# A change to a kernel

A Trainium2 kernel in Tile. Each change is traced through the code before it is run; then its result is given, and at the end why.

## The inputs

From the reference program:

~~~python
kernel_name = 'mk_perceiver_d1_seqx_r2_65d88d'
~~~

The reference program's inputs, by name, type and shape:

~~~text
x: float32 [1, 512, 512]
ctx_1024: float32 [1, 8192, 512]
L0_xattn_Wq: float32 [512, 1024]
L0_xattn_bq: float32 [1024]
L0_xattn_Wk: float32 [512, 1024]
L0_xattn_bk: float32 [1024]
L0_xattn_Wv: float32 [512, 1024]
L0_xattn_bv: float32 [1024]
L0_xattn_Wo: float32 [1024, 512]
L0_xattn_bo: float32 [512]
L0_attn_norm1_w: float32 [512]
L0_attn_norm2_w: float32 [512]
L0_attn_in_proj_w: float32 [2048, 512]
L0_attn_conv_w: float32 [1024, 1, 4]
L0_attn_conv_b: float32 [1024]
L0_attn_x_proj_w: float32 [64, 1024]
L0_attn_dt_proj_w: float32 [1024, 32]
L0_attn_dt_proj_b: float32 [1024]
L0_attn_A_log: float32 [1024, 16]
L0_attn_D: float32 [1024]
L0_attn_out_proj_w: float32 [512, 1024]
L0_attn_w1: float32 [2048, 512]
L0_attn_w3: float32 [2048, 512]
L0_attn_w2: float32 [512, 2048]
L0_ffn_router_w: float32 [16, 512]
L0_ffn_gate_up_w: float32 [16, 512, 1024]
L0_ffn_down_w: float32 [16, 512, 512]
L0_ffn_shared_gate_w: float32 [1024, 512]
L0_ffn_shared_up_w: float32 [1024, 512]
L0_ffn_shared_down_w: float32 [512, 1024]
~~~

## The kernel

This version passes the check below. Parts that the changes do not touch are left out, as marked.

~~~python
from contextlib import ExitStack
import concourse.bass as bass
import concourse.tile as tile
from concourse import mybir
from concourse.masks import make_identity
from concourse._compat import with_exitstack
F16 = mybir.dt.float16
F32 = mybir.dt.float32
AF = mybir.ActivationFunctionType
ALU = mybir.AluOpType
AX = mybir.AxisListType
PSUM = bass.MemoryType.PSUM
DRAM = bass.MemoryType.DRAM
P = 128
NQ = 512
DM = 512
NC4 = DM // P
NPAIR = 8
CH = 512
NCH = 8192 // CH
NT = CH // P
WS = 16.0
WF = 64.0
# ... lines 24 to 29 stand in the diff
    const = ctx.enter_context(tc.tile_pool(name="const", bufs=1))
    scr = ctx.enter_context(tc.tile_pool(name="scr", bufs=1, space=DRAM))
    ident = const.tile([P, P], F32, name="ident")
    make_identity(nc, ident)
    x_sb = const.tile([P, 4, DM], F32, name="x_sb")
    oT = const.tile([P, 2, NPAIR, NQ], F16, name="oT", tag="big16")
# ... lines 36 to 44 stand in the diff
    }
    y_d = scr.tile([(16 + NOV) * P, DM], F32, name="y_d")
    xd_d = scr.tile([(16 + NOV) * P, 2 * DM], F16, name="xd_d")
    def norm_stats(pool, src, tag):
        st = pool.tile([P, 4, 6], F32, name=f"st_{tag}", tag="st")
        mv = pool.tile([P, 4, 2], F32, name=f"mv_{tag}", tag="mv")
        for i in range(4):
            nc.vector.bn_stats(st[:, i, :], src[:, i, :])
            nc.vector.bn_aggr(mv[:, i, :], st[:, i, :])
        return mv
    def layernorm(pool, dst, src, tag, eps=1e-5):
        mv = norm_stats(pool, src, tag)
        rs = pool.tile([P, 4], F32, name=f"rs_{tag}", tag="rs")
        nc.vector.tensor_scalar(rs, mv[:, :, 1], eps, None, ALU.add)
        nc.scalar.activation(rs, rs, AF.Sqrt)
        nc.vector.reciprocal(rs, rs)
        for i in range(4):
            nc.vector.tensor_scalar(
                dst[:, i, :], src[:, i, :], mv[:, i, 0:1], rs[:, i : i + 1], ALU.subtract, ALU.mult
            )
    def rmsnorm(pool, dst, src, tag, eps=1e-6):
        mv = norm_stats(pool, src, tag)
        ms = pool.tile([P, 4], F32, name=f"ms_{tag}", tag="ms")
        nc.vector.tensor_mul(ms, mv[:, :, 0], mv[:, :, 0])
        nc.vector.tensor_add(ms, ms, mv[:, :, 1])
        nc.vector.tensor_scalar(ms, ms, eps, None, ALU.add)
        nc.scalar.activation(ms, ms, AF.Sqrt)
        nc.vector.reciprocal(ms, ms)
        for i in range(4):
            nc.vector.tensor_scalar(dst[:, i, :], src[:, i, :], ms[:, i : i + 1], None, ALU.mult)
    def transpose_split(psp, tag, src, hi, lo, scale=None, full=None):
        for d in range(NC4):
            pt = psp.tile([P, NQ], F32, name=f"pt_{tag}", tag=tag)
            for i in range(4):
                nc.tensor.transpose(pt[:, i * P : (i + 1) * P], src[:, i, d * P : (d + 1) * P], ident)
            if scale is None:
                nc.scalar.copy(hi[:, d, :], pt)
                nc.vector.tensor_tensor(lo[:, d, :], pt, hi[:, d, :], ALU.subtract)
                if full is not None:
                    nc.scalar.copy(full[:, d, :], pt)
            else:
                sc = scale[:, d : d + 1]
                nc.scalar.activation(hi[:, d, :], pt, AF.Copy, scale=sc)
                nc.vector.scalar_tensor_tensor(lo[:, d, :], pt, sc, hi[:, d, :], ALU.mult, ALU.subtract)
    def split_dve(hi, lo, src):
        nc.vector.tensor_copy(hi, src)
        nc.vector.tensor_tensor(lo, src, hi, ALU.subtract)
    nc.scalar.preload_act_table_set("natural_log_exp_and_others")
    late, attn = ExitStack(), ExitStack()
# ... lines 94 to 122 stand in the diff
    bq_sb = sb1.tile([P, NPAIR], F32, name="bq_sb")
    bk_sb = sb1.tile([P, NPAIR], F32, name="bk_sb")
    bv_sb = L.tile([P, NPAIR], F32, name="bv_sb")
    nc.sync.dma_start(bq_sb, a["bq"])
# ... lines 127 to 144 stand in the diff
        nc.sync.dma_start(bo_bc, a["bo"].to_broadcast((P, DM)))
        for i in range(4):
            nc.gpsimd.tensor_tensor(x_sb[:, i, :], x_sb[:, i, :], bo_bc, ALU.add)
    def mm3(ps, wh, wl, xh, xl, n, start=True, stop=True):
        for i in range(n):
# ... lines 150 to 171 stand in the diff
            u = sb3.tile([P, 2, 2, CH], F16, name="ctxc", tag="phl" if c % 2 else "ctxc", bufs=4)
            t.append(u)
            f = sb2.tile([P, 2, CH], F32, name="cf", tag="p32", bufs=4)
            nc.sync.dma_start(f, a["ctx"][c][:, j : j + 2])
            if j:
                nc.vector.tensor_copy(u[:, 0], f)
            else:
                nc.scalar.copy(u[:, 0], f)
            nc.vector.tensor_tensor(u[:, 1], f, u[:, 0], ALU.subtract)
            nc.sync.dma_start(ctx_d[c][:, j // 2], u)
        return t
    def ctx_load(c):
        t = []
        for j in range(2):
            u = sb3.tile([P, 2, 2, CH], F16, name="ctxc", tag="ctxc", bufs=4)
            nc.sync.dma_start(u, ctx_d[c][:, j])
            t.append(u)
        return t
    def kproj_units(p, c, ct, w, ks):
        wh, wl = w
        ps = ps_j.tile([P, CH], F32, name="psk", tag="pj")
        for i in range(NC4):
            nc.tensor.matmul(ps, lhsT=wh[:, i, :], rhs=ct[i // 2][:, 0, i % 2, :], start=i == 0, stop=False)
# ... lines 195 to 216 stand in the diff
            sl = slice((2 * j + t) * P, (2 * j + t + 1) * P)
            for i in range(NC4):
                nc.tensor.matmul(ps[:, t, :], lhsT=ct[i // 2][:, 0, i % 2, sl], rhs=wh[:, i, :], start=i == 0, stop=False)
# ... lines 220 to 257 stand in the diff
            nc.sync.dma_start(
# ... lines 259 to 376 stand in the diff
                    u = next(side[0], None)
# ... lines 378 to 459 stand in the diff
        for k in range(16 + NOV):
            nc.sync.dma_start(xd_d[k * P : (k + 1) * P, :], zero)
            if k >= 16 + MOV:
                nc.sync.dma_start(y_d[k * P : (k + 1) * P, :], zero.bitcast(F32))
            if k % 4 == 3 or k == 15 + NOV:
                yield
        for name in mlp_d:
            for i, dst in enumerate(mlp_d[name]):
                f = sb2.tile([P, 1024], F32, name="mpf", tag="wst", bufs=1)
                nc.sync.dma_start(f, a[name][:, i])
                yield
                for h in range(2):
                    sl = slice(h * 512, h * 512 + 512)
                    hl = sb2.tile([P, 2, 512], F16, name="mph", tag="t2k", bufs=2)
                    nc.vector.tensor_scalar(hl[:, 0], f[:, sl], WF, None, ALU.mult)
                    nc.vector.scalar_tensor_tensor(hl[:, 1], f[:, sl], WF, hl[:, 0], ALU.mult, ALU.subtract)
                    nc.sync.dma_start(dst[:, :, sl], hl)
# ... lines 477 to 550 stand in the diff
    for _ in tl:
        pass
def tail(tc, a, out, const, scr, ident, x_sb, mlp_d, oT, y_d, xd_d, psums):
    nc = tc.nc
    IW = 1.0 / WF
    H = 256
    I32 = mybir.dt.int32
    U32 = mybir.dt.uint32
    ps_s, ps_o, ps_j = psums
    oTh, oTl = oT[:, 0], oT[:, 1]
    es, M = ExitStack(), ExitStack()
    def pool(st, name, side):
        return st.enter_context(tc.tile_pool(name=name, bufs=1, side=side, reuse_waits="tile"))
    T, F = pool(es, "T", "left"), pool(es, "F", "left")
    m1, m2 = pool(M, "m1", "left"), pool(M, "m2", "left")
    def acc(i):
        if i < 3:
            return ps_s.tile([P, DM], F32, name=f"acc{i}", tag="pss")
        return ps_o.tile([P, DM], F32, name="acc3", tag="po")
    def lnexp():
        tc.keep_in_program_order(nc.scalar.preload_act_table_set("natural_log_exp_and_others"))
    def rsqrt(out_, t, n, tag):
        nc.scalar.activation(out_, t, AF.Ln)
        nc.scalar.activation(out_, out_, AF.Exp, scale=-0.5)
        w = T.tile([P, n], F32, name=f"nw_{tag}", tag=f"nwt{n}", bufs=2)
        nc.vector.tensor_mul(w, out_, out_)
        nc.vector.tensor_mul(w, w, t)
        nc.vector.tensor_scalar(w, w, -0.5, 1.5, ALU.mult, ALU.add)
        nc.vector.tensor_mul(out_, out_, w)
    def stats(src, n, tag):
        st = T.tile([P, n, 6], F32, name=f"st_{tag}", tag=f"st{n}", bufs=2)
        mv = T.tile([P, n, 2], F32, name=f"mv_{tag}", tag=f"mv{n}", bufs=2)
        for i in range(n):
            nc.vector.bn_stats(st[:, i, :], src[:, i, :])
            nc.vector.bn_aggr(mv[:, i, :], st[:, i, :])
        return mv
    def small(n, name):
        return T.tile([P, n], F32, name=name, tag=f"sm{n}", bufs=6)
    def transposeT(src, hi, lo, scale=None):
        for dd in (0, 2):
            pt = ps_j.tile([P, 2, H], F32, name="pt", tag="pj")
            for d in range(2):
                for i in range(2):
                    nc.tensor.transpose(
                        pt[:, d, i * P : (i + 1) * P], src[:, i, (dd + d) * P : (dd + d + 1) * P], ident
                    )
            if scale is None:
                nc.scalar.copy(hi[:, dd : dd + 2, :], pt)
                nc.vector.tensor_tensor(lo[:, dd : dd + 2, :], pt, hi[:, dd : dd + 2, :], ALU.subtract)
            else:
                for d in range(2):
                    sc = scale[:, dd + d : dd + d + 1]
                    nc.scalar.activation(hi[:, dd + d, :], pt[:, d], AF.Copy, scale=sc)
                    nc.vector.scalar_tensor_tensor(
                        lo[:, dd + d, :], pt[:, d], sc, hi[:, dd + d, :], ALU.mult, ALU.subtract
                    )
    def mm_block(ps, w, j, xh, xl, first=True):
        wr = w.rearrange("p x (b d m) -> p x b d m", b=2, d=NC4)
        for i in range(NC4):
            nc.tensor.matmul(ps, lhsT=wr[:, 0, j, i, :], rhs=xh[:, i, :], start=i == 0, stop=False)
            nc.tensor.matmul(ps, lhsT=wr[:, 0, j, i, :], rhs=xl[:, i, :], start=False, stop=False)
            nc.tensor.matmul(ps, lhsT=wr[:, 1, j, i, :], rhs=xh[:, i, :], start=False, stop=i == NC4 - 1)
    def mm_down(ps, xh, xl, w, j, start, stop):
        wh, wl = w[:, 0, j * 512 : j * 512 + 512], w[:, 1, j * 512 : j * 512 + 512]
        nc.tensor.matmul(ps, lhsT=xh, rhs=wh, start=start, stop=False)
        nc.tensor.matmul(ps, lhsT=xh, rhs=wl, start=False, stop=False)
        nc.tensor.matmul(ps, lhsT=xl, rhs=wh, start=False, stop=stop)
    nw = T.tile([P, 2, NC4], F32, name="nw")
    nc.sync.dma_start(nw[:, 0], a["nw1"])
    nc.sync.dma_start(nw[:, 1], a["nw2"])
# ... lines 621 to 626 left out
    nc.scalar.activation(Av, Av, AF.Exp)
    nc.vector.tensor_scalar(Av, Av, -1.0, None, ALU.mult)
# ... lines 629 to 633 left out
    nc.scalar.activation(xpw[:, 0], xpf, AF.Copy, scale=WF)
    nc.vector.scalar_tensor_tensor(xpw[:, 1], xpf, WF, xpw[:, 0], ALU.mult, ALU.subtract)
# ... lines 636 to 640 left out
    for h in range(2):
        sl = slice(h * 512, h * 512 + 512)
        dtf = m2.tile([32, 512], F32, name="dtf", tag="w2k", bufs=5)
        nc.sync.dma_start(dtf, a["dtw"][:, sl])
        nc.scalar.activation(dtw[0:32, sl], dtf, AF.Copy, scale=WF)
        nc.vector.scalar_tensor_tensor(dtw[64:96, sl], dtf, WF, dtw[0:32, sl], ALU.mult, ALU.subtract)
        dbf = m2.tile([1, 512], F32, name="dbf", tag="w2k", bufs=5)
        nc.sync.dma_start(dbf, a["dtb"][:, sl])
        dbh = m2.tile([1, 2, 512], F16, name="dbh", tag="w2k", bufs=5)
        nc.scalar.activation(dbh[:, 0], dbf, AF.Copy, scale=WF)
        nc.vector.scalar_tensor_tensor(dbh[:, 1], dbf, WF, dbh[:, 0], ALU.mult, ALU.subtract)
        nc.sync.dma_start(dtw[96:97, sl], dbh[:, 0])
        nc.sync.dma_start(dtw[97:98, sl], dbh[:, 1])
    nc.scalar.copy(dtw[32:64], dtw[0:32])
    u_sb = T.tile([P, 4, DM], F32, name="u_sb")
# ... lines 656 to 660 left out
    bc_d = [scr.tile([32, H], F32, name=f"bc_d{s}") for s in range(2)]
    def wload(n, i):
        w = F.tile([P, 2, 1024], F16, name="wpm", tag="wpm", bufs=5)
        nc.sync.dma_start(w, mlp_d[n][i])
# ... lines 665 to 667 left out
    def prep(s):
        ts_ = slice(2 * s, 2 * s + 2)
        cols = slice(s * H, s * H + H)
        mv = stats(x_sb[:, ts_, :], 2, f"l1{s}")
        v1, r1, v2, r2 = (small(2, f"{n}{s}") for n in ("v1", "r1", "v2", "r2"))
        nc.vector.tensor_scalar(v1, mv[:, :, 1], 1e-5, None, ALU.add)
# ... lines 674 to 676 left out
        nc.vector.tensor_scalar(v2, v2, 1e-6, None, ALU.add)
        rsqrt(r2, v2, 2, f"b{s}")
        nc.vector.tensor_mul(r2, r2, r1)
        h = F.tile([P, 2, DM], F32, name="h", tag="h", bufs=1)
        for i in range(2):
            nc.vector.tensor_scalar(
                h[:, i], x_sb[:, 2 * s + i], mv[:, i, 0:1], r2[:, i : i + 1], ALU.subtract, ALU.mult
            )
        for i in range(2):
            nc.vector.tensor_scalar(
                u_sb[:, 2 * s + i], x_sb[:, 2 * s + i], mv[:, i, 0:1], r1[:, i : i + 1], ALU.subtract, ALU.mult
            )
        hp = m2.tile([P, 2, NC4, H], F16, name="hT", bufs=2)
        hT[s] = hp
        transposeT(h, hp[:, 0], hp[:, 1], scale=nw[:, 0])
        yield
        xs = m2.tile([P, 2, 8, H], F16, name="xs")
        xcs = []
        def silu_split(s, i, src):
            for j in range(2):
                e = 2 * i + j
                nc.scalar.activation(xin[s][:, e], src[:, j], AF.Silu, bias=cb[:, e : e + 1])
                nc.scalar.activation(xs[:, 0, e, :], src[:, j], AF.Silu, bias=cb[:, e : e + 1])
            es_ = slice(2 * i, 2 * i + 2)
            nc.vector.tensor_tensor(xs[:, 1, es_, :], xin[s][:, es_], xs[:, 0, es_, :], ALU.subtract)
        for i in range(4):
            wi = wload("inp", i)
            ps = ps_j.tile([P, 2, H], F32, name="pxz", tag="pj")
            for j in range(2):
                mm_block(ps[:, j, :], wi, j, hp[:, 0], hp[:, 1])
# ... lines 707 to 748 left out
        nc.scalar.activation(xd, psd, AF.Copy, scale=IW)
# ... lines 750 to 758 left out
        for nq in range(4):
# ... lines 760 to 764 left out
    def delta(s, q):
# ... lines 766 to 771 left out
        rl = w2("rl")
        nc.scalar.activation(ex, pd, AF.Abs, scale=IW)
        nc.scalar.activation(rl, pd, AF.Relu, scale=IW)
        nc.scalar.activation(ex, ex, AF.Exp, scale=-1.0)
# ... lines 776 to 788 left out
        nc.scalar.activation(zs, pz, AF.Silu, scale=IW)
# ... lines 790 to 792 left out
    def scan(s, b):
        q, j = b // 2, b % 2
        if j == 0:
            dlu[s, q].append(ps_s.tile([P, 2, H], F32, name="py", tag="pss"))
        dl, du, zs, py = dlu[s, q]
        for nq in range(4):
# ... lines 799 to 818 left out
        dl, du, zs, py = dlu.pop((s, q))
# ... lines 820 to 823 left out
    def outproj(s, yT, h2, fill=None):
        wout = [wload("outp", i) for i in range(4)]
        for i in range(2):
            px = ps_j.tile([P, DM], F32, name="px", tag="pj")
            for k in range(8):
                sl = slice(i * P, (i + 1) * P)
# ... lines 830 to 833 left out
        ms, rr = small(2, f"ms{s}"), small(2, f"rr{s}")
# ... lines 835 to 845 left out
    def ffn(s, h2, names, pm):
        nf = len(mlp_d[names[0]])
        for f2 in range(nf):
            wg, wu, wd = (wload(n, f2) for n in names)
            pg = ps_j.tile([P, 2, H], F32, name="pg", tag="pj")
            pu = ps_j.tile([P, 2, H], F32, name="pu", tag="pj")
# ... lines 852 to 855 left out
            g = F2.tile([P, 2, H], F32, name="g32", bufs=2)
            nc.scalar.activation(g, pg, AF.Silu, scale=IW)
            nc.vector.scalar_tensor_tensor(g, pu, IW, g, ALU.mult, ALU.mult)
            gg = F2.tile([P, 2, 2, H], F16, name="gg", bufs=2)
# ... lines 860 to 862 left out
            for i in range(2):
                sl = slice(i * P, (i + 1) * P)
# ... lines 865 to 876 left out
    def ln2(s, xT, fill=lambda: None):
# ... lines 878 to 890 left out
        pl = ps_j.tile([P, 2, 16], F32, name="plg", tag="pj")
        for i in range(2):
            sl = slice(i * P, (i + 1) * P)
# ... lines 894 to 903 left out
        return F2.tile([P, 2, NC4, H], F16, name="h2", bufs=2)
    def wo_proj(s):
        w = [wload("Wo", i) for i in range(4)]
        for i in range(2 * s, 2 * s + 2):
            px = ps_j.tile([P, DM], F32, name="pwo", tag="pj")
            sl = slice(i * P, (i + 1) * P)
# ... lines 910 to 913 left out
    for _ in wo_proj(0):
        yield False
    for _ in prep(0):
# ... lines 917 to 919 left out
    F2, m3 = pool(es, "F2", "right"), pool(M, "m3", "right")
# ... lines 921 to 929 left out
    for _ in wo_proj(1):
# ... lines 931 to 936 left out
    for i, (s, q) in enumerate(seq):
# ... lines 938 to 942 left out
        if (s, q) == (1, 0):
            outproj(0, yTs[-1], h2s[0])
            ml = ffn(0, h2s[0], MLP, [acc(3), acc(3)])
            yTs.append(m3.tile([P, 2, 8, H], F16, name="yT", bufs=2))
# ... lines 947 to 961 left out
    for _ in ml:
# ... lines 963 to 974 left out
                    w = F.tile([P, 2, 1024], F16, name="wpm", tag="wpm", bufs=5)
# ... lines 976 to 1000 left out
    for _ in mlp1:
# ... lines 1002 to 1008 left out
    mx = G.tile([P, 4, 8], F32, name="mx8")
# ... lines 1010 to 1061 left out
    ct = G.tile([P, NOV, 16], F32, name="ct")
# ... lines 1063 to 1080 left out
    def moe_in(k):
        xd = g2.tile([P, 2, NC4, P], F16, name="xd", bufs=3)
        nc.sync.dma_start(xd, xd_d[k * P : (k + 1) * P, :].rearrange("t (x d m) -> t x d m", x=2, d=NC4))
        pt = ps_j.tile([P, 2, NC4, P], F16, name="pxd", tag="pj")
# ... lines 1085 to 1090 left out
    def moe_up(xk, ws, mid):
        pg = ps_j.tile([P, 512], F32, name="pmg", tag="pj")
        pu = ps_j.tile([P, 512], F32, name="pmu", tag="pj")
# ... lines 1094 to 1103 left out
        nc.scalar.activation(g, pg, AF.Silu, scale=IW)
        nc.vector.scalar_tensor_tensor(g, pu, IW, g, ALU.mult, ALU.mult)
        gg = F2.tile([P, 2, 512], F16, name="mgg", tag="gg", bufs=2)
# ... lines 1107 to 1109 left out
    def moe_turn(gg):
        pt = ps_j.tile([P, 2, NC4, P], F16, name="pmt", tag="pj")
# ... lines 1112 to 1118 left out
        py = acc(k % 4)
# ... lines 1120 to 1127 left out
        nc.scalar.activation(yo, py, AF.Copy, scale=IW)
# ... lines 1129 to 1143 left out
    for _ in rs0:
        pass
    for _ in ffn(1, xT1, RS, [acc(3), acc(3)]):
# ... lines 1147 to 1223 left out
~~~

## The check

Each version is built for the chip and then run in the instruction-level simulator with its race detector on. The run must end, and the outputs must be finite and agree with the reference within bounds. A version can fail by a data race, a semaphore race, a deadlock, NaN or inf, wrong values, a read of memory that it has not written, or a refusal by the build. The simulator fills memory that was never written with NaN and refuses most reads of bytes that still belong to an earlier tile. Tile gives a tile its slot at its first write; tiles of one tag take their slots in the order in which the code first writes them, while other ready work may be reordered; a deadlock over slots is found when the kernel is built. The race detector takes semaphore waits and drains, with what follows from them, as order. Queue order serves between TensorE's matmuls and transposes, except in the row-tile case below; on another engine it does not order a compute instruction's write after an earlier compute instruction's read, whatever the distance. It also counts as data races, when nothing orders them, two engines on one PSUM bank and 32-partition quadrant, reads included; two matmuls from different row tiles of one tiling mode into one bank and quadrant; and two Pool instructions in which different Q7 cores both read or both write the same 16 partitions, the cores being counted from each operand's start partition. A wait on an engine's compute instruction covers its earlier compute instructions. Most reads of SBUF or PSUM bytes last written under another tensor's name are refused, padding included.

## Change 1, to the kernel above

~~~diff
--- before.py
+++ after.py
@@ -24,6 +24,11 @@
 PSHIFT = 6.93
 NOV, MOV = 7, 2
 VW = 130
+NPASS = NPAIR // 2
+NDC = NCH // 2
+HQ = NQ // 2
+NSTEP = 32
+PASSN = 16 * (4 * 2592 + 8 * 406) + 2 * 2592 + 600
 @with_exitstack
 def perceiver_layer(ctx: ExitStack, tc: tile.TileContext, a: dict, out: bass.AP):
     nc = tc.nc
@@ -36,9 +41,10 @@
     oTh, oTl = oT[:, 0], oT[:, 1]
     ctx_d = [scr.tile([P, 2, 2, 2, CH], F16, name=f"ctx_d{c}") for c in range(NCH)]
     v_d = [
-        [scr.tile([P, NT, 4, VW], F16, name=f"v_d{g}_{c}") for c in range(NCH)]
-        for g in range(4)
+        [scr.tile([P, 2 * NT, 4, VW], F16, name=f"v_d{g}_{c}") for c in range(NDC)]
+        for g in range(NPASS)
     ]
+    k_d = [[scr.tile([P, 2, 2 * CH], F16, name=f"k_d{p}_{c}") for c in range(NDC)] for p in range(NPAIR)]
     mlp_d = {
         n: [scr.tile([P, 2, 1024], F16, name=f"{n}_d{i}") for i in range(k)]
         for n, k in (("inp", 8), ("outp", 4), ("w1", 8), ("w3", 8), ("w2", 8), ("rsg", 4), ("rsu", 4), ("rsd", 4), ("Wo", 4))
@@ -94,29 +100,27 @@
     def R(es, name, bufs):
         return es.enter_context(tc.tile_pool(name=name, bufs=bufs, side="right", reuse_waits="tile"))
     ps_s = ctx.enter_context(tc.tile_pool(name="ps_s", bufs=3, space=PSUM))
-    ps_o = ctx.enter_context(tc.tile_pool(name="ps_o", bufs=2, space=PSUM))
-    ps_j = ctx.enter_context(tc.tile_pool(name="ps_j", bufs=3, space=PSUM))
+    ps_o = ctx.enter_context(tc.tile_pool(name="ps_o", bufs=1, space=PSUM))
+    ps_j = ctx.enter_context(tc.tile_pool(name="ps_j", bufs=4, space=PSUM))
     L = R(late, "late", 1)
     sb1 = R(attn, "a1", 1)
     sb2 = R(attn, "a2", 2)
     sb3 = R(attn, "a3", 3)
-    NK = NCH + 4
-    last = [((NPAIR - 1) * NCH + c) % NK for c in range(NCH)]
-    ktiles = [(L if i in last else sb1).tile([P, 2, CH], F16, name=f"k{i}") for i in range(NK)]
     NB = 3
     btiles = []
     for i in range(NB):
-        b = L.tile([P, 2, CH], F16, name=f"kb{i}")
+        b = L.tile([P, 2, 2 * CH], F16, name=f"kb{i}")
         nc.gpsimd.memset(b[64:128], 0.0)
         nc.gpsimd.memset(b[64:65], WS * 8.0)
         btiles.append(b)
+    NQT = 4
     qlms = []
-    qhhs = [(L if i == (NPAIR - 1) % 3 else sb1).tile([P, 2, NQ], F16, name=f"qhh{i}") for i in range(3)]
-    for i in range(3):
-        t = (L if i == (NPAIR - 1) % 3 else sb1).tile([P, 2, NQ], F16, name=f"qlm{i}")
+    qhhs = [(L if i == (NPAIR - 1) % NQT else sb1).tile([P, 2, NQ], F16, name=f"qhh{i}") for i in range(NQT)]
+    for i in range(NQT):
+        t = (L if i == (NPAIR - 1) % NQT else sb1).tile([P, 2, NQ], F16, name=f"qlm{i}")
         nc.gpsimd.memset(t[64:128], 0.0)
         qlms.append(t)
-    vss = [sb1.tile([P, 2, 4, VW], F16, name=f"vs{i}") for i in range(2)]
+    vss = [sb1.tile([P, 2, 4, VW], F16, name=f"vs{i}") for i in range(3)]
     for t in vss:
         nc.gpsimd.memset(t[:, :, :, 128:129], WS)
         nc.gpsimd.memset(t[:, :, :, 129:130], 0.0)
@@ -127,18 +131,18 @@
     nc.sync.dma_start(bk_sb, a["bk"])
     nc.sync.dma_start(bv_sb, a["bv"])
     nc.vector.tensor_scalar(bk_sb, bk_sb, WS, None, ALU.mult)
-    def load_w(src, n, tag, stage=("wst", 1)):
+    def load_w(src, n, tag, stage=("wst", 1), bufs=2):
         st = sb2.tile([P, NC4, n], F32, name=f"wst_{tag}", tag=stage[0], bufs=stage[1])
         nc.sync.dma_start(st, src)
-        hi = sb2.tile([P, NC4, n], F16, name=f"wh_{tag}", tag=f"wh{tag}")
-        lo = sb2.tile([P, NC4, n], F16, name=f"wl_{tag}", tag=f"wl{tag}")
+        hi = sb2.tile([P, NC4, n], F16, name=f"wh_{tag}", tag=f"wh{tag}", bufs=bufs)
+        lo = sb2.tile([P, NC4, n], F16, name=f"wl_{tag}", tag=f"wl{tag}", bufs=bufs)
         nc.scalar.activation(hi, st, AF.Copy, scale=WS)
         nc.vector.scalar_tensor_tensor(lo, st, WS, hi, ALU.mult, ALU.subtract)
         return hi, lo
     xTh = sb1.tile([P, NC4, NQ], F16, name="xTh")
     xTl = sb1.tile([P, NC4, NQ], F16, name="xTl")
     def first_norm():
-        xn = sb2.tile([P, 4, DM], F32, name="xn", tag="runm", bufs=1)
+        xn = sb2.tile([P, 4, DM], F32, name="xn", tag="runm0", bufs=1)
         layernorm(sb1, xn, x_sb, "ln0")
         transpose_split(ps_j, "pj", xn, xTh, xTl)
         bo_bc = sb2.tile([P, DM], F32, name="bo_bc", tag="t2k", bufs=2)
@@ -150,22 +154,25 @@
             nc.tensor.matmul(ps, lhsT=wh(i), rhs=xh(i), start=start and i == 0, stop=False)
             nc.tensor.matmul(ps, lhsT=wh(i), rhs=xl(i), start=False, stop=False)
             nc.tensor.matmul(ps, lhsT=wl(i), rhs=xh(i), start=False, stop=stop and i == n - 1)
-    def qproj(p, w=None):
-        wh, wl = w or load_w(a["Wq"][p], P, "q")
+    state = [dict() for _ in range(NPAIR)]
+    def qproj(p, w):
+        wh, wl = w
         ps = ps_j.tile([P, NQ], F32, name=f"psq{p}", tag="pj")
         mm3(ps, lambda i: wh[:, i, :], lambda i: wl[:, i, :], lambda i: xTh[:, i, :], lambda i: xTl[:, i, :], NC4)
         q32 = sb2.tile([P, NQ], F32, name="q32", tag="t2k", bufs=2)
         nc.scalar.activation(q32, ps, AF.Identity, bias=bq_sb[:, p : p + 1], scale=1.0 / WS)
-        hl = sb2.tile([P, 2, NQ], F16, name="qhl", tag="t2k", bufs=2)
-        split_dve(hl[:, 0, :], hl[:, 1, :], q32)
-        qhh = qhhs[p % 3]
-        qlm = qlms[p % 3]
+        qh = sb2.tile([P, NQ], F16, name="qh", bufs=4)
+        ql = sb2.tile([P, NQ], F16, name="ql", tag="t2k", bufs=2)
+        split_dve(qh, ql, q32)
+        qhh = qhhs[p % NQT]
+        qlm = qlms[p % NQT]
         for hh in range(2):
             s = slice(hh * 64, hh * 64 + 64)
-            nc.sync.dma_start(qhh[0:64, hh, :], hl[s, 0, :])
-            nc.sync.dma_start(qhh[64:128, hh, :], hl[s, 0, :])
-            nc.sync.dma_start(qlm[0:64, hh, :], hl[s, 1, :])
-        return qhh, qlm
+            nc.sync.dma_start(qhh[0:64, hh, :], qh[s])
+            nc.sync.dma_start(qhh[64:128, hh, :], qh[s])
+            nc.sync.dma_start(qlm[0:64, hh, :], ql[s])
+        state[p]["q"] = qhh, qlm
+        return qh
     def ctx_first(c):
         t = []
         for j in (0, 2):
@@ -195,22 +202,19 @@
             nc.tensor.matmul(ps, lhsT=wh[:, i, :], rhs=ct[i // 2][:, 1, i % 2, :], start=False, stop=False)
             nc.tensor.matmul(ps, lhsT=wl[:, i, :], rhs=ct[i // 2][:, 0, i % 2, :], start=False, stop=i == NC4 - 1)
             if i < NC4 - 1:
-                yield 3
-        hl = sb3.tile([P, 2, CH], F16, name="khl", bufs=2)
+                yield 648
+        hl = sb3.tile([P, 2, CH], F16, name="khl", bufs=5)
         bk = bk_sb[:, p : p + 1]
         nc.scalar.activation(hl[:, 0, :], ps, AF.Identity, bias=bk)
         nc.vector.scalar_tensor_tensor(hl[:, 1, :], ps, bk, hl[:, 0, :], ALU.add, ALU.subtract)
-        k = ktiles[(p * NCH + c) % NK]
-        for hh in range(2):
-            s = slice(hh * 64, hh * 64 + 64)
-            nc.sync.dma_start(k[0:64, hh, :], hl[s, 0, :])
-            nc.sync.dma_start(k[64:128, hh, :], hl[s, 1, :])
-        ks[c] = k
-        yield 3
+        cs = (c % 2) * CH
+        nc.sync.dma_start(k_d[p][c // 2][:, :, cs : cs + CH], hl)
+        ks[c] = hl
+        yield 648
     vcount = [0]
     def vproj_units(g, c, ct, w, j):
         wh, wl = w
-        vs = vss[vcount[0] % 2]
+        vs = vss[vcount[0] % 3]
         vcount[0] += 1
         ps = ps_j.tile([P, 2, 256], F32, name="psv", tag="pj")
         for t in range(2):
@@ -220,38 +224,46 @@
                 nc.tensor.matmul(ps[:, t, :], lhsT=ct[i // 2][:, 0, i % 2, sl], rhs=wl[:, i, :], start=False, stop=False)
                 nc.tensor.matmul(ps[:, t, :], lhsT=ct[i // 2][:, 1, i % 2, sl], rhs=wh[:, i, :], start=False, stop=i == NC4 - 1)
                 if i == 1 or (i == 3 and t == 0):
-                    yield 3
+                    yield 648
         pv = ps.rearrange("p t (h d) -> p t h d", d=64)
         nc.scalar.copy(vs[:, :, :, 64:128], pv)
         nc.vector.tensor_tensor(vs[:, :, :, 0:64], pv, vs[:, :, :, 64:128], ALU.subtract)
-        nc.sync.dma_start(v_d[g][c][:, 2 * j : 2 * j + 2], vs)
-        yield 3
-    def smax_units(p, c, qhh, ks, runm):
-        k = ks[c]
-        for hh in range(2):
-            sf = sb3.tile([P, 4, CH], F16, name="sf", bufs=2)
-            for qt in range(4):
-                ps = ps_j.tile([P, CH], F32, name="psx", tag="pj")
-                nc.tensor.matmul(ps, lhsT=qhh[:, hh, qt * P : (qt + 1) * P], rhs=k[:, hh, :], start=True, stop=True)
-                nc.scalar.activation(sf[:, qt, :], ps, AF.Copy, scale=1.0 / (8.0 * WS))
-                if qt < 3:
-                    yield 1
-            r = runm[:, hh * 4 : hh * 4 + 4, :]
+        tt = (c % 2) * NT + 2 * j
+        nc.sync.dma_start(v_d[g][c // 2][:, tt : tt + 2], vs)
+        yield 648
+    def smax_units(c, qh, kh, runm, wide):
+        for q2 in range(2):
+            sf = sb3.tile([P, 2, 2, CH], F16, name="sf", bufs=2)
+            pss = []
+            for qi in range(2):
+                qt = 2 * q2 + qi
+                for hh in range(2):
+                    s = slice(hh * 64, hh * 64 + 64)
+                    ps = (ps_s if wide and qi else ps_j).tile([P, CH], F32, name="psx", tag="pss" if wide and qi else "pj")
+                    nc.tensor.matmul(ps, lhsT=qh[s, qt * P : (qt + 1) * P], rhs=kh[s, 0, :], start=True, stop=True)
+                    pss.append((sf[:, qi, hh, :], ps))
+                if wide and not qi:
+                    continue
+                for dst, ps in pss:
+                    nc.scalar.activation(dst, ps, AF.Copy, scale=1.0 / (8.0 * WS))
+                pss = []
+                if not qi:
+                    yield 406
+            r = runm[:, 2 * q2 : 2 * q2 + 2]
             if c == 0:
                 nc.vector.tensor_copy(r, sf)
             else:
                 nc.vector.tensor_tensor(r, r, sf, ALU.max)
-            yield 1
-    def maxrow_units(p, runm, qlm):
-        m = sb2.tile([P, 8], F32, name="mx")
-        for hh in range(2):
-            r = runm[:, hh * 4 : hh * 4 + 4, :]
-            for w in (256, 128):
-                nc.vector.tensor_tensor(r[:, :, 0:w], r[:, :, 0:w], r[:, :, w : 2 * w], ALU.max)
-            nc.vector.tensor_reduce(m[:, hh * 4 : hh * 4 + 4], r[:, :, 0:128], axis=AX.X, op=ALU.max)
+            yield 626 if wide else 406
+    def maxrow_units(p, runm):
+        qlm = state[p]["q"][1]
+        m = sb2.tile([P, 2, 4], F32, name="mx")
+        for w in (256, 128):
+            nc.vector.tensor_tensor(runm[:, :, :, 0:w], runm[:, :, :, 0:w], runm[:, :, :, w : 2 * w], ALU.max)
+        nc.vector.tensor_reduce(m.rearrange("p h q -> p q h"), runm[:, :, :, 0:128], axis=AX.X, op=ALU.max)
         yield 0
         pt = ps_j.tile([P, P], F32, name="ptm", tag="pj")
-        nc.tensor.transpose(pt[0:8, :], m, ident)
+        nc.tensor.transpose(pt[0:8, :], m.rearrange("p h q -> p (h q)"), ident)
         r = sb2.tile([8, P], F16, name="mrow")
         nc.scalar.activation(r, pt[0:8, :], AF.Copy, bias=PSHIFT, scale=-1.0)
         for hh in range(2):
@@ -259,118 +271,82 @@
                 qlm[64:65, hh, :].rearrange("o (a b) -> o a b", b=P), r[hh * 4 : hh * 4 + 4, :]
             )
         state[p]["ready"] = True
-        yield 0
+        yield 300
     bcount = [0]
-    def main_load(p, c, ks):
-        g, pp = p // 2, p % 2
+    def main_load(p, c):
         b = btiles[bcount[0] % NB]
         bcount[0] += 1
-        nc.sync.dma_start(b[0:64], ks[c][0:64])
-        v = L.tile([P, NT, 2, VW], F16, name="v", bufs=3)
-        nc.sync.dma_start(v, v_d[g][c][:, :, 2 * pp : 2 * pp + 2])
-        return b, v
-    def scores(n, st):
-        c, t = (n % NSTEP) // NT, n % NT
-        b, v = st["bv"][c]
-        k, qhh, qlm = st["ks"][c], st["q"][0], st["q"][1]
-        sl = slice(t * P, (t + 1) * P)
+        kd = k_d[p][c].rearrange("(h d) x n -> d x h n", h=2)
+        k = L.tile([P, 2, 2 * CH], F16, name="k", bufs=3)
+        nc.sync.dma_start(k[0:64], kd[:, 0])
+        nc.sync.dma_start(k[64:128], kd[:, 1])
+        nc.sync.dma_start(b[0:64], kd[:, 0])
+        v = L.tile([P, 2 * NT, 2, VW], F16, name="v", bufs=3)
+        nc.sync.dma_start(v, v_d[p // 2][c][:, :, 2 * (p % 2) : 2 * (p % 2) + 2])
+        return k, b, v
+    def scores(u, m, ld, sp):
+        p, h = u
+        k, b, v = ld
+        qhh, qlm = state[p]["q"]
+        qs = slice(h * HQ, (h + 1) * HQ)
         pss = []
-        for hh in range(2):
-            ps = ps_s.tile([P, NQ], F32, name="pss", tag="pss")
+        for i in range(2):
+            t = (m % 4) * 2 + i
+            sl = slice(t * P, (t + 1) * P)
+            ps = ps_s.tile([P, 2, HQ], F32, name="pss", tag="pss")
             pss.append(ps)
-            nc.tensor.matmul(ps, lhsT=k[:, hh, sl], rhs=qhh[:, hh, :], start=True, stop=False)
-            nc.tensor.matmul(ps, lhsT=b[:, hh, sl], rhs=qlm[:, hh, :], start=False, stop=True)
-        p32 = sb2.tile([P, 2, NQ], F32, name="p32", tag="p32", bufs=4)
-        phl = sb3.tile([P, 2, 2, NQ], F16, name="phl", tag="phl", bufs=4)
+            for hh in range(2):
+                nc.tensor.matmul(ps[:, hh], lhsT=k[:, hh, sl], rhs=qhh[:, hh, qs], start=True, stop=False)
+                nc.tensor.matmul(ps[:, hh], lhsT=b[:, hh, sl], rhs=qlm[:, hh, qs], start=False, stop=True)
+        p32 = sp[0].tile([P, 2, 2, HQ], F32, name="p32", tag="p32", bufs=sp[2])
+        phl = sp[1].tile([P, 2, 2, 2, HQ], F16, name="phl", tag="phl", bufs=4)
         ph, pl = phl[:, 0], phl[:, 1]
         sc = 1.0 / (8.0 * WS)
-        cast = n % 2 == 1
-        for hh in range(2):
-            nc.scalar.activation(p32[:, hh], pss[hh], AF.Exp, scale=sc)
+        cast = m % 2 == 1
+        for i in range(2):
+            nc.scalar.activation(p32[:, i], pss[i], AF.Exp, scale=sc)
             if not cast:
-                nc.scalar.activation(ph[:, hh], pss[hh], AF.Exp, scale=sc)
+                nc.scalar.activation(ph[:, i], pss[i], AF.Exp, scale=sc)
         if cast:
             nc.vector.tensor_copy(ph, p32)
         nc.vector.tensor_tensor(pl, p32, ph, ALU.subtract)
-        return v, t, ph, pl
-    def av_block(po, v, t, ph, pl, nq, first, last):
+        return v, ph, pl
+    def av(po, m, x):
+        v, ph, pl = x
+        kw = dict(skip_group_check=True)
+        for i in range(2):
+            t = (m % 4) * 2 + i
+            last = m == NSTEP - 1 and i == 1
+            for hh in range(2):
+                vl, vh1 = v[:, t, hh, 0:64], v[:, t, hh, 64:129]
+                for qt in range(2):
+                    o, qs = po[:, hh, qt, :], slice(qt * P, (qt + 1) * P)
+                    first = m == 0 and i == 0 and hh == 0 and qt == 0
+                    nc.tensor.matmul(o, lhsT=ph[:, i, hh, qs], rhs=vh1, start=first, stop=False, **kw)
+                    nc.tensor.matmul(o[:, 0:64], lhsT=ph[:, i, hh, qs], rhs=vl, start=False, stop=False, **kw)
+                    nc.tensor.matmul(o, lhsT=pl[:, i, hh, qs], rhs=vh1, start=False, stop=last, **kw)
+    def unit_end(u, po, sp):
+        p, h = u
+        oq = sp.tile([P, 2, 2, 64], F32, name="oq", tag="oq", bufs=1)
+        rl = sp.tile([P, 2, 2], F32, name="rl", tag="rl", bufs=1)
+        nc.vector.reciprocal(rl, po[:, :, :, 64])
         for hh in range(2):
-            vl, vh1 = v[:, t, hh, 0:64], v[:, t, hh, 64:129]
-            for qt in range(nq):
-                o, qs = po(hh, qt), slice(qt * P, (qt + 1) * P)
-                kw = dict(skip_group_check=True)
-                nc.tensor.matmul(o, lhsT=ph[:, hh, qs], rhs=vh1, start=first(hh, qt), stop=False, **kw)
-                nc.tensor.matmul(o[:, 0:64], lhsT=ph[:, hh, qs], rhs=vl, start=False, stop=False, **kw)
-                nc.tensor.matmul(o, lhsT=pl[:, hh, qs], rhs=vh1, start=False, stop=last, **kw)
-    def av(n, st, x):
-        v, t, ph, pl = x
-        m = n % NSTEP
-        av_block(
-            lambda hh, qt: st["po"][hh][:, qt, :], v, t, ph, pl, 4,
-            lambda hh, qt: m == 0 and qt == 0, m == NSTEP - 1,
-        )
-    HQ = NQ // 2
-    def scores_half(m, h, st, hp):
-        c, t = m // NT, m % NT
-        b, v = st["bv"][c]
-        k, qhh, qlm = st["ks"][c], st["q"][0], st["q"][1]
-        sl, qs = slice(t * P, (t + 1) * P), slice(h * HQ, (h + 1) * HQ)
-        ps = ps_s.tile([P, 2, HQ], F32, name="psh", tag="pss")
-        for hh in range(2):
-            nc.tensor.matmul(ps[:, hh], lhsT=k[:, hh, sl], rhs=qhh[:, hh, qs], start=True, stop=False)
-            nc.tensor.matmul(ps[:, hh], lhsT=b[:, hh, sl], rhs=qlm[:, hh, qs], start=False, stop=True)
-        p32 = hp[0].tile([P, 2, HQ], F32, name="p32h", tag="p32", bufs=4)
-        phl = hp[1].tile([P, 2, 2, HQ], F16, name="phlh", tag="phl", bufs=4)
-        ph, pl = phl[:, 0], phl[:, 1]
-        sc = 1.0 / (8.0 * WS)
-        nc.scalar.activation(p32, ps, AF.Exp, scale=sc)
-        if m % 4 == 0:
-            nc.vector.tensor_copy(ph, p32)
-        else:
-            nc.scalar.activation(ph, ps, AF.Exp, scale=sc)
-        nc.vector.tensor_tensor(pl, p32, ph, ALU.subtract)
-        return v, t, ph, pl
-    def av_half(m, po, x):
-        v, t, ph, pl = x
-        av_block(
-            lambda hh, qt: po[:, hh, qt, :], v, t, ph, pl, 2,
-            lambda hh, qt: m == 0 and hh == 0 and qt == 0, m == NSTEP - 1,
-        )
-    def turn_out(sp, p, oq, nq, q0):
-        pt = ps_j.tile([P, nq, P], F32, name="pto", tag="pj")
-        for qt in range(nq):
+            nc.vector.tensor_tensor(
+                oq[:, :, hh, :], po[:, hh, :, 0:64], rl[:, hh].unsqueeze(2).to_broadcast((P, 2, 64)), ALU.mult
+            )
+        yield
+        pt = ps_j.tile([P, 2, P], F32, name="pto", tag="pj")
+        for qt in range(2):
             nc.tensor.transpose(pt[:, qt, :], oq[:, qt].rearrange("q h d -> q (h d)"), ident)
         bv = bv_sb[:, p : p + 1]
-        qs = slice(q0, q0 + nq * P)
+        qs = slice(h * HQ, (h + 1) * HQ)
         ptf = pt.rearrange("d q n -> d (q n)")
         nc.scalar.activation(oTh[:, p, qs], ptf, AF.Identity, bias=bv)
         nc.vector.scalar_tensor_tensor(oTl[:, p, qs], ptf, bv, oTh[:, p, qs], ALU.add, ALU.subtract)
-    def quotient(sp, heads, nq):
-        oq = sp.tile([P, nq, 2, 64], F32, name="oq", tag="t2k", bufs=2)
-        for hh, o in enumerate(heads):
-            rl = sp.tile([P, nq], F32, name="rl", tag="rl", bufs=2)
-            nc.vector.reciprocal(rl, o[:, :, 64])
-            nc.vector.tensor_tensor(
-                oq[:, :, hh, :], o[:, :, 0:64], rl.unsqueeze(2).to_broadcast((P, nq, 64)), ALU.mult
-            )
-        return oq
-    def end_half(p, h, po, sp):
-        oq = quotient(sp, [po[:, hh] for hh in range(2)], 2)
-        turn_out(sp, p, oq, 2, h * HQ)
-    def main_end(p, po):
-        oq = quotient(sb2, po, 4)
         yield
-        turn_out(sb2, p, oq, 4, 0)
-        yield
-    NSTEP = NCH * NT
-    state = [dict() for _ in range(NPAIR)]
-    LEAD = 2
-    def vsched(p, c):
-        return [p]
+    passes = [0]
     def filler():
         side = []
-        wvs = {}
-        mr = None
         def pump(k):
             for _ in range(k):
                 while side:
@@ -378,82 +354,69 @@
                     if u is None:
                         side.pop(0)
                         continue
+                    yield u
                     if u:
+                        break
+        def pass_weights(g):
+            pr = (2 * g, 2 * g + 1)
+            return (
+                [load_w(a["Wk"][p], P, "k", bufs=4) for p in pr],
+                load_w(a["Wv"][g], 256, "v"),
+                [load_w(a["Wq"][p], P, "q") for p in pr],
+            )
+        mr = []
+        for g in range(NPASS):
+            pr = (2 * g, 2 * g + 1)
+            if g == 0:
+                wk0 = load_w(a["Wk"][0], P, "k", bufs=4)
+                nct = ctx_first(0)
+                wk = [wk0, load_w(a["Wk"][1], P, "k", ("p32", 4), bufs=4)]
+                wv = load_w(a["Wv"][0], 256, "v", ("p32", 4))
+                nc.sync.dma_start(x_sb, a["x"])
+                wq = [load_w(a["Wq"][p], P, "q", ("t2k", 2)) for p in pr]
+            else:
+                wk, wv, wq = nw
+                qh = [qproj(p, w) for p, w in zip(pr, wq)]
+                yield 2 * 2592
+            runm = [sb2.tile([P, 4, 2, CH], F16, name=f"runm{i}", tag=f"runm{i}", bufs=1) for i in range(2)] if g else None
+            ks = [[None] * NCH for _ in pr]
+            for c in range(NCH):
+                if c == NCH - 2 and g < NPASS - 1:
+                    nw = pass_weights(g + 1)
+                ct = nct
+                nxt = g * NCH + c + 1
+                if nxt < NPASS * NCH:
+                    nct = ctx_first(nxt) if nxt < NCH else ctx_load(nxt % NCH)
+                gens = [kproj_units(p, c, ct, wk[i], ks[i]) for i, p in enumerate(pr)]
+                gens += [vproj_units(g, c, ct, wv, j) for j in range(2)]
+                for n, gen in enumerate(gens):
+                    for u in gen:
                         yield u
-                        break
-        def flush():
+                        yield from pump(1)
+                    if mr and c == 0:
+                        yield from mr.pop(0)
+                if g == 0 and c == 0:
+                    first_norm()
+                    qh = [qproj(p, w) for p, w in zip(pr, wq)]
+                    yield 2 * 2592
+                    runm = [sb2.tile([P, 4, 2, CH], F16, name=f"runm{i}", tag=f"runm{i}", bufs=1) for i in range(2)]
+                side += [smax_units(c, qh[i], ks[i][c], runm[i], g == 0) for i in range(2)]
             while side:
-                for u in side.pop(0):
-                    yield u
-        for p in range(NPAIR):
-            st = state[p]
-            if p == 0:
-                wk = load_w(a["Wk"][0], P, "k")
-                nct = ctx_first(0)
-                wvs[0] = load_w(a["Wv"][0], 256, "v", ("acc0", 2))
-                nc.sync.dma_start(x_sb, a["x"])
-                wq = load_w(a["Wq"][0], P, "q", ("t2k", 2))
-            else:
-                wk, wq = nw
-                st["q"] = qproj(p, wq)
-                runm = sb2.tile([P, 8, CH], F16, name="runm", tag="runm", bufs=1)
-            st["ks"] = [None] * NCH
-            for c in range(NCH):
-                if c == (NCH - 1 if p else NCH - 4) and p < NPAIR - 1:
-                    nw = load_w(a["Wk"][p + 1], P, "k"), load_w(a["Wq"][p + 1], P, "q")
-                    if p % 2:
-                        wvs[p // 2 + 1] = load_w(a["Wv"][p // 2 + 1], 256, "v")
-                ct = nct
-                nxt = p * NCH + c + 1
-                if nxt < NPAIR * NCH:
-                    nct = ctx_first(nxt) if nxt < NCH else ctx_load(nxt % NCH)
-                gens = [kproj_units(p, c, ct, wk, st["ks"])]
-                for x in vsched(p, c):
-                    gens.append(vproj_units(x // 2, c, ct, wvs[x // 2], x % 2))
-                cost = 12 * len(gens) + 8
-                for gen in gens:
-                    for u in gen:
-                        yield u / cost
-                        for v in pump(1 if len(gens) > 1 else 2):
-                            yield v / cost
-                    if mr is not None and c == 1:
-                        for u in mr:
-                            yield 0
-                        mr = None
-                for x in vsched(p, c):
-                    vdone.add((x // 2, c, x % 2))
-                for v in flush():
-                    yield v / cost
-                if p == 0 and c == 0:
-                    first_norm()
-                    st["q"] = qproj(0, wq)
-                    runm = sb2.tile([P, 8, CH], F16, name="runm", tag="runm", bufs=1)
-                if p and c == 0:
-                    mr = maxrow_units(p - 1, prevm, state[p - 1]["q"][1])
-                    yield next(mr)
-                side.append(smax_units(p, c, st["q"][0], st["ks"], runm))
-                yield None
-            prevm = runm
-        for u in flush():
-            yield u / 8
-        yield None
-        mr = maxrow_units(p, runm, st["q"][1])
-        yield next(mr)
-        yield 0.75
-        for u in mr:
-            yield 0
-        yield None
-    vdone = set()
-    PE = {mybir.EngineType.PE}
+                yield from pump(1)
+            mr = [maxrow_units(p, runm[i]) for i, p in enumerate(pr)]
+            for x in mr:
+                yield next(x)
+            if g == NPASS - 1:
+                for x in mr:
+                    yield from x
+            passes[0] = g + 1
     fill = filler()
     done = [0.0]
-    def advance(cells):
-        while done[0] < cells:
-            u = next(fill, 1e9)
-            if u is None:
-                done[0] = float(int(done[0] + 1e-6) + 1 if done[0] - int(done[0]) > 1e-6 else int(done[0]))
-            else:
-                done[0] = min(done[0] + u, float(int(done[0]) + 1 - 1e-4)) if u < 1e8 else 1e9
+    def advance(ns):
+        while done[0] < ns:
+            u = next(fill, None)
+            done[0] = 1e12 if u is None else done[0] + u
+    PE = {mybir.EngineType.PE}
     def weight_prep():
         zero = sb2.tile([P, 2 * DM], F16, name="zero", tag="t2k", bufs=2)
         nc.gpsimd.memset(zero, 0.0)
@@ -477,74 +440,79 @@
                     yield
     ms = ExitStack()
     ms.enter_context(tc.manual_schedule(engines=PE))
-    if True:
-        advance(NCH + LEAD)
-        pend = []
-        early = weight_prep()
-        for n in range((NPAIR - 1) * NSTEP):
-            p, m = n // NSTEP, n % NSTEP
-            st = state[p]
-            if m == 0:
-                assert st.get("ready")
-                st["po"] = [ps_o.tile([P, 4, 65], F32, name=f"po{hh}", tag="po") for hh in range(2)]
-                st["bv"] = {}
-            if m % NT == 0:
-                c = m // NT
-                for cc in (0, 1) if c == 0 else (c + 1,):
-                    if cc < NCH:
-                        assert {(p // 2, cc, 0), (p // 2, cc, 1)} <= vdone
-                        st["bv"][cc] = main_load(p, cc, st["ks"])
-            cur = scores(n, st)
-            tgt = lambda f: (p + 1) * NCH + LEAD + (m + f) / NT
-            advance(tgt(0.5))
-            if len(pend) > 1:
-                av(*pend.pop(0))
-            if p and m == 1:
-                ender = main_end(p - 1, state[p - 1]["po"])
-                next(ender)
-            if p and m == 4:
-                next(ender)
-            advance(tgt(1.0))
-            pend.append((n, st, cur))
-            if 4 <= m < 52 and m % 2 == 0:
-                next(early, None)
-        st = state[NPAIR - 1]
-        assert st.get("ready") and next(early, 1) == 1
-        hp = (sb2, sb3)
-        for h in range(2):
-            po = ps_o.tile([P, 2, 2, 65], F32, name=f"poh{h}", tag="po")
-            q = []
-            st["bv"] = {}
-            for m in range(NSTEP):
-                if m % NT == 0:
-                    c = m // NT
-                    for cc in (0, 1) if c == 0 else (c + 1,):
-                        if cc < NCH:
-                            st["bv"][cc] = main_load(NPAIR - 1, cc, st["ks"])
-                cur = scores_half(m, h, st, hp)
-                if pend:
-                    av(*pend.pop(0))
-                while not pend and len(q) >= 2:
-                    av_half(q[0][0], po, q.pop(0)[1])
-                q.append((m, cur))
-                if h == 0 and m == 1:
-                    ender = main_end(NPAIR - 2, state[NPAIR - 2]["po"])
-                    next(ender)
-                if h == 0 and m == 4:
-                    next(ender)
-                if h == 1:
-                    if m == 0:
-                        tl = tail(tc, a, out, const, scr, ident, x_sb, mlp_d, oT, y_d, xd_d, (ps_s, ps_o, ps_j))
-                        ready = False
-                    if m >= 2 and not ready:
-                        ready = next(tl)
-            for x in q:
-                av_half(x[0], po, x[1])
-            end_half(NPAIR - 1, h, po, hp[0])
-            if h == 0:
-                attn.close()
-                ms.close()
-                hp = (R(late, "late2", 1),) * 2
+    units = [(p, h) for p in range(NPAIR) for h in range(2)]
+    NLAST = len(units) - 1
+    LEAD = 11500
+    loads = {}
+    def load(j):
+        if j < len(units) * NDC:
+            loads[j] = main_load(units[j // NDC][0], j % NDC)
+    while passes[0] < 1:
+        advance(done[0] + 1)
+    start = done[0]
+    load(0)
+    advance(start + LEAD)
+    load(1)
+    pend, enders, early = [], [], weight_prep()
+    NFILL = 12 * NSTEP - 4
+    rate = (NPASS - 1) * PASSN / NFILL
+    sp = (sb2, sb3, 4)
+    po = None
+    def drain():
+        pu, pm, px, ppo = pend.pop(0)
+        av(ppo, pm, px)
+        if pm == NSTEP - 1:
+            e = unit_end(pu, ppo, sp[0])
+            next(e)
+            enders.append(e)
+    for n in range(NLAST * NSTEP):
+        u, m = units[n // NSTEP], n % NSTEP
+        if m == 0:
+            assert state[u[0]].get("ready"), u
+            po = ps_o.tile([P, 2, 2, 65], F32, name="po", tag="po")
+        if m % 4 == 0 and n:
+            load(n // 4 + 1)
+        cur = scores(u, m, loads[n // 4], sp)
+        advance(start + LEAD + (n + 0.5) * rate)
+        if enders and m == 4:
+            for _ in enders.pop(0):
+                pass
+        while len(pend) > (2 if m == 2 else 1):
+            drain()
+        advance(start + LEAD + (n + 1.0) * rate)
+        pend.append((u, m, cur, po))
+        if n < NFILL and n % 2 == 0:
+            next(early, None)
+    while pend:
+        drain()
+    assert next(early, 1) == 1 and next(fill, None) is None
+    while enders:
+        for _ in enders.pop(0):
+            pass
+    attn.close()
+    ms.close()
+    late2 = R(late, "late2", 1)
+    sp = (late2, late2, 3)
+    po = ps_o.tile([P, 2, 2, 65], F32, name="po", tag="po")
+    u = units[NLAST]
+    ready, tl = False, None
+    for m in range(NSTEP):
+        n = NLAST * NSTEP + m
+        if m % 4 == 0:
+            load(n // 4 + 1)
+        cur = scores(u, m, loads[n // 4], sp)
+        while len(pend) > 1:
+            drain()
+        pend.append((u, m, cur, po))
+        if m == 0:
+            tl = tail(tc, a, out, const, scr, ident, x_sb, mlp_d, oT, y_d, xd_d, (ps_s, ps_o, ps_j))
+        for _ in range(2):
+            if m >= 1 and not ready:
+                ready = next(tl)
+    while pend:
+        drain()
+    for _ in enders.pop(0):
+        pass
     while not ready:
         ready = next(tl)
     late.close()
~~~

### Trace

1. The diff, hunk by hunk.
- Constants: NPASS=4, NDC=8, HQ=256, NSTEP=32, PASSN.
- DRAM: `v_d` holds double chunks, and `k_d` is new.
- Pools: `ps_o` bufs 2 to 1, `ps_j` bufs 3 to 4. `ktiles` is removed, `btiles` doubled, q tiles now 4, `vss` now 3.
- `load_w` takes bufs; `xn` gets tag `runm0`.
- `qproj` stores `state[p]["q"]` and returns `qh`. `kproj_units` stores to `k_d`. `vproj_units` writes the double chunks.
- `smax_units` reads 64-partition halves; `maxrow_units` is reshaped.
- `main_load`, `scores`, `av` and `unit_end` now work on half-query units with one `po`.
- `filler`/`advance` count ns; the driver runs 16 units of 32 steps and then enters `tail`.

2. PSUM space. `ps_s` 3, `ps_o` 1 and `ps_j` 4 make 8 banks of 2 KiB, as 3+2+3 did. Each `[P, CH]` F32 tile is 2048 bytes. `po` is 2·2·65·4 = 1040 bytes, one bank.

3. `smax_units` row tiles. The hh=0 matmul reads partitions 0..63 and hh=1 reads 64..127. Do they share a bank? Each allocates its own `ps` tile, so each has its own bank. A reused bank passes through the ACT copy that reads it. In wide mode two tiles come from `pj` and two from `pss`, within 4 and 3 slots. Both operands of each matmul start at the same partition.

4. Accumulation in `av`. `first = m == 0 and i == 0 and hh == 0 and qt == 0` clears the bits of the whole bank on all four quadrants. The other three column groups find clear bits and overwrite, then add. This is the idiom the Trainium skill's PSUM page gives for groups with disjoint columns. In `scores`, the two hh groups of one `ps` run start to stop in turn, hh=0 finishing before hh=1 starts, so clearing bits does no harm.

5. One slot for `po` in attention. The last `av` of a unit is followed in `drain` by `next(e)`, which emits the reciprocal and both multiplies that read `po`. The next unit's first `av` is a later drain. Those readers depend only on matmuls already issued, so a single slot is enough here.

6. K layout. `k_d[p][c]` is [P,2,1024]; "(h d) x n -> d x h n" gives [64,2,2,1024]. `kd[:, 0]` is hi as [64,2,1024], which fits `k[0:64]`; lo goes to `k[64:128]`. `b` gets hi below and the constant row at 64. The shapes agree.

7. Builder assertions. `weight_prep` yields 6 times for the zero fills and 3 times for each of 52 blocks, 162 in all; the driver calls it 190 times. A pass costs 16·(10368+3248)+5784 = 223640 = PASSN. The rate is 3·223640/380 = 1765.6 ns per step. The filler is therefore drained before step 380. Pair 2 is ready about 228824 after `start`; by n=128 the target is 11500+225994 = 237494. The `ready` assertion holds.

8. Is a q tile rewritten too early? `start` already includes pass 1's first 2·2592. The rest of pass 1 costs 217856+600 = 218456. The target at n=117.5 is 11500+207458 = 218958, so `qproj(4)` and `qproj(5)` are emitted at n=117. With `qhhs[p % NQT]`, pair 5 writes `qhhs[1]` and `qlms[1]`. Pair 1's units run n=64..127, so `scores` at n=118..127 come later in the code and read pair 5's queries. Tracked dependencies preserve that order rather than undoing it. This is a wrong-value fault; pass 3 repeats it around n=243 for pair 3.

9. Who else uses `ps_o`? `tail` receives it. `acc(3)` returns `ps_o.tile([P, DM], F32, name="acc3", tag="po")`. The printed `ffn` calls that take it are `ffn(0, h2s[0], MLP, [acc(3), acc(3)])` and `ffn(1, xT1, RS, [acc(3), acc(3)])`. Each makes two full-bank tiles of tag `po`, where only one slot now exists.

10. Are both alive together? `ffn` takes `pm` once, outside `for f2 in range(nf)`, and has `for i in range(2)` with a 128-token slice inside each f2. `mm_down` has start and stop arguments for a sum over blocks. The lines that index `pm` (865 to 876) are left out; the printed structure gives one accumulator per token block, carried over nf=8. So `pm[0]` is written at f2=0, then `pm[1]` needs its slot, while `pm[0]` still has writes at f2=1..7.

11. Could reordering finish `pm[0]` first? The f2=2 contribution needs a third `gg`, whose tag has bufs=2. The first `gg` is freed only after the `pm[1]` matmuls of f2=0. Likewise `wpm` has 5 slots, three are taken per f2, and `wd` of f2=0 is held by `pm[1]`. So `pm[0]` cannot complete. `pm[1]` waits for `pm[0]`'s release, and that release waits on work behind `pm[1]`. The cycle closes.

12. SBUF. The 40 KiB of `ktiles` goes away; wider k, b, v, `runm`, `runm0`, `khl` and `qh` add somewhat more. The total cannot be formed from the printed lines.

13. Weighing. Step 8 would give finite wrong values, but only when the kernel runs. Steps 9 to 11 form a slot cycle that holds on every schedule and is found while the kernel is built, so it comes first. The forecast is a deadlock over the single `po` slot in `ffn`.

Verdict before the run: it deadlocks (chance of passing: 3 in 100).

### Result

The version deadlocked.

~~~text
DeadlockException: Deadlock detected!
Tile acc3_34356 (needed by I-34577, InstMatmult from kernel.py::583) is waiting for a slot of tag 'po' of pool 'ps_o' (bufs=1); all of that tag's slots are held by acc3_34355.
Tile gg_34813 (needed by I-34814, InstTensorCopy from kernel.py::828) is waiting for a slot of tag 'gg' (without tag= or offset=, a tile's tag is its name) of pool 'F2' (bufs=2); all of that tag's slots are held by gg_34514, gg_34642.
Tile g32_35109 (needed by I-35110, InstActivation from kernel.py::825) is waiting for a slot of tag 'g32' (without tag= or offset=, a tile's tag is its name) of pool 'F2' (bufs=2); all of that tag's slots are held by g32_34810, g32_34938.
Tile wpm_35181 (needed by I-35182, InstDMACopy from kernel.py::632) is waiting for a slot of tag 'wpm' (without tag= or offset=, a tile's tag is its name) of pool 'F' (bufs=5); all of that tag's slots are held by wpm_34459, wpm_34587, wpm_34758, wpm_34886, wpm_35057.
If the tiles on a line above must be live at the same time, raise bufs= for their tag or give some of them another tag.
  line 1187, in kernel: with _tile.TileContext(nc) as tc:
~~~

## Trying a fix

Steps 9 to 11 hold: `acc3_34356` is `pm[1]`, waiting for the single `po` slot held by `acc3_34355`; the `gg`, `g32` and `wpm` lines follow. The slot moved from `ps_o` to `ps_j`, so `acc` must follow. Step 8's query overwrite also needs a fifth tile pair.

~~~diff
--- before.py
+++ after.py
@@ -114,5 +114,5 @@
         nc.gpsimd.memset(b[64:65], WS * 8.0)
         btiles.append(b)
-    NQT = 4
+    NQT = 5
     qlms = []
     qhhs = [(L if i == (NPAIR - 1) % NQT else sb1).tile([P, 2, NQ], F16, name=f"qhh{i}") for i in range(NQT)]
@@ -162,5 +162,5 @@
         q32 = sb2.tile([P, NQ], F32, name="q32", tag="t2k", bufs=2)
         nc.scalar.activation(q32, ps, AF.Identity, bias=bq_sb[:, p : p + 1], scale=1.0 / WS)
-        qh = sb2.tile([P, NQ], F16, name="qh", bufs=4)
+        qh = sb2.tile([P, NQ], F16, name="qh", bufs=2)
         ql = sb2.tile([P, NQ], F16, name="ql", tag="t2k", bufs=2)
         split_dve(qh, ql, q32)
@@ -204,5 +204,5 @@
             if i < NC4 - 1:
                 yield 648
-        hl = sb3.tile([P, 2, CH], F16, name="khl", bufs=5)
+        hl = sb3.tile([P, 2, CH], F16, name="khl", bufs=4)
         bk = bk_sb[:, p : p + 1]
         nc.scalar.activation(hl[:, 0, :], ps, AF.Identity, bias=bk)
@@ -532,8 +532,11 @@
     T, F = pool(es, "T", "left"), pool(es, "F", "left")
     m1, m2 = pool(M, "m1", "left"), pool(M, "m2", "left")
+    acc3 = []
     def acc(i):
         if i < 3:
             return ps_s.tile([P, DM], F32, name=f"acc{i}", tag="pss")
-        return ps_o.tile([P, DM], F32, name="acc3", tag="po")
+        acc3.append(i)
+        ps, tag = (ps_o, "po") if len(acc3) % 2 else (ps_j, "pj")
+        return ps.tile([P, DM], F32, name="acc3", tag=tag)
     def lnexp():
         tc.keep_in_program_order(nc.scalar.preload_act_table_set("natural_log_exp_and_others"))
~~~

One accumulator of each pair takes `po`, the other one of four `pj` slots, leaving the former three. With NQT=5, pairs 5, 6 and 7 reuse tiles of finished pairs 0, 1 and 2. The added 4 KiB is offset by 2 KiB each from `qh` and `khl`, whose live tiles number two and three. Left-out uses of `acc(3)` that overlap out of turn remain the main risk, with faults the deadlock hid. Chance of passing: 77 in 100.

The patched version passed the check.

The run confirms that the patched version builds and agrees with the reference; it was not run on a chip. The patch cures the slot cycle. It gives up one `ps_j` bank whenever an `acc3` tile takes `pj`, in the `py = acc(k % 4)` calls too. The query tiles were mended in the same try, so neither that hunk nor the smaller `qh` and `khl` counts are proven alone.

## Why change 1 failed

The rule that decides the case comes from the message: tiles that must be live at the same time need as many slots in their tag. `ffn` takes `pm` once and serves every `f2` with it. Before the change, `ps_o` with `bufs=2` gave each accumulator of the pair its own slot. Which of the two printed calls is stuck the message does not say; likely the first.

On a chip. The build stops while the instructions are being ordered, so no program exists and nothing reaches a chip.

The trace in hindsight. The forecast of a deadlock was right. Steps 9 to 11 decided it; the carrying of `pm` over all blocks rested partly on left-out lines, and the held `acc3` and the third `gg` in the message bear it out.

Step 7 is false in one number: "ready about 228824". At pass 2, chunk 0, `mr.pop(0)` follows the first generator, so pair 2 is ready at 223640 + 2592 = 226232; the assertion still holds against 237494.

Step 8's second fault recounts correctly: `qproj(5)` at n=117 overwrites the tiles of pair 1, read until n=127. No run showed it, since the build stopped first; the patched version has `NQT = 5`, so it was never tried with four pairs of tiles.

Step 1 is loose on `tail`: the driver creates it at `m == 0` of the last unit and advances it from `m == 1`, while that unit still runs, not after all 16 units. The slot cycle does not rest on this.

To carry over. When a pool's bufs is cut for one phase, list every later user of that tag, helpers in other functions included, and count the tiles that must be live at the same time, such as accumulators carried together across a loop.
